# A change to a kernel

A Trainium2 kernel in raw Bass. Each change is traced through the code before it is run; then its result is given, and at the end why.

## The inputs

The reference program's inputs, by name, type and shape:

~~~text
x: float32 [32, 32, 128]
ctx_1024: float32 [32, 257, 128]
L0_xattn_wq: float32 [128, 128]
L0_xattn_bq: float32 [128]
L0_xattn_wk: float32 [128, 128]
L0_xattn_bk: float32 [128]
L0_xattn_wv: float32 [128, 128]
L0_xattn_bv: float32 [128]
L0_xattn_wo: float32 [128, 128]
L0_xattn_bo: float32 [128]
L0_attn_WA: float32 [128, 128]
L0_attn_WB: float32 [128, 128]
L0_attn_WAf: float32 [128, 128]
L0_attn_WBf: float32 [128, 128]
L0_attn_w1: float32 [1, 128]
L0_attn_w2: float32 [1, 128]
L0_attn_b: float32 [1]
L0_attn_Wc: float32 [1, 128]
L0_ffn_gate_kernel: float32 [128, 8]
L0_ffn_w0: float32 [8, 128, 512]
L0_ffn_w1: float32 [8, 128, 512]
L0_ffn_wo: float32 [8, 512, 128]
~~~

## The kernel

This version passes the check below. Parts that the changes do not touch are left out, as marked.

~~~python
from contextlib import ExitStack
import concourse.bass as bass
from concourse import mybir
F32 = mybir.dt.float32
F32R = mybir.dt.float32r
BF16 = mybir.dt.bfloat16
I32 = mybir.dt.int32
U32 = mybir.dt.uint32
ALU = mybir.AluOpType
ACT = mybir.ActivationFunctionType
AX = mybir.AxisListType
B, SQ, D = 32, 32, 128
SKV = 257
KEYS = 256
H, HD = 16, 8
G, J = 4, 4
TOK = B * SQ
NT = TOK // 128
BPT = 128 // SQ
E, F, FC = 8, 512, 4
HALF = TOK // 2
HT = NT // 2
TOPK = 2
SLOT_TILES = (TOPK * TOK + E * 127) // 128
# ... lines 25 to 31 stand in the diff
V_BQ, V_BK, V_BV, V_W1, V_W2, V_B = (slice(n, n + 1) for n in range(6))
K_BUFS, V_BUFS, CTX_BUFS = 3, 4, 3
def build(nc, x, ctx_keys, ctx_last, weights, vectors, rows, gate, w01, wo, out):
    with ExitStack() as stack:
        def sb(name, shape, dt=F32):
            return stack.enter_context(nc.sbuf_tensor(name, shape, dt))
        def sem(name):
            return stack.enter_context(nc.semaphore(name))
        x_tok = sb("x_tok", [128, NT, D])
        x1_tok = sb("x1_tok", [128, NT, D])
        x2_tok = sb("x2_tok", [128, NT, D])
        w_sb = sb("w_sb", [128, 6 * D])
        vec_sb = sb("vec_sb", [128, 6])
        row_sb = sb("row_sb", [128, 1, D])
        gate_sb = sb("gate_sb", [128, E])
        last_sb = sb("last_sb", [128, B])
        ident = sb("ident", [128, 128])
# ... lines 49 to 54 left out
        norm_ft = sb("norm_ft", [128, TOK])
# ... lines 56 to 62 left out
        q_ft = sb("q_ft", [128, TOK])
# ... lines 64 to 75 left out
        o_ft = sb("o_ft", [128, TOK])
# ... lines 77 to 80 left out
        att_ft = sb("att_ft", [128, TOK])
# ... lines 82 to 84 left out
        u_x1 = sb("u_x1", [128, NT, D])
        gamma = sb("gamma", [128, NT])
        top = sb("top", [128, NT, 8])
        top_at = sb("top_at", [128, NT, 8], U32)
        top_d = sb("top_d", [128, NT])
        pick = sb("pick", [128, TOPK, NT, E])
        chosen = sb("chosen", [128, NT, E], BF16)
        before = sb("before", [128, 128], BF16)
        ones = sb("ones", [128, 128], BF16)
        expert_before = sb("expert_before", [128, E, E])
        tile_starts = sb("tile_starts", [128, E])
        tile_no = sb("tile_no", [128, SLOT_TILES])
        square = sb("square", [128, E, E])
        n_tiles = sb("n_tiles", [128, E])
        first_tile = sb("first_tile", [128, E])
        end_tile = sb("end_tile", [128, E])
        slot = sb("slot", [128, NT, E])
# ... lines 102 to 133 stand in the diff
        kv_bank = bank[6]
        o_bank = bank[7]
        x_in = [sem(f"x_in{n}") for n in range(2)]
        w_in, vec_in, row_in, gate_in, last_in = (
            sem(n) for n in ("w_in", "vec_in", "row_in", "gate_in", "last_in"))
        ctx_in = [sem(f"ctx_in{n}") for n in range(CTX_BUFS)]
        expert_in, table_stored = sem("expert_in"), sem("table_stored")
        slot_in = [sem(f"slot_in{n}") for n in range(SLOT_BUFS)]
        y_stored = [sem(f"y_stored{n}") for n in range(Y_BUFS)]
        plane_in = [sem(f"plane_in{n}") for n in range(2 * TOPK)]
        first_added, sum_ready, out_done = sem("first_added"), sem("sum_ready"), sem("out_done")
        kv_done, k_ready, k_last_ready, v_ready, qbd_ready = (
            sem(n) for n in ("kv_done", "k_ready", "k_last_ready", "v_ready", "qbd_ready"))
        scores_done, max_ready, probs_ready, pt_done, pt0_ready, pt1_ready = (
            sem(n) for n in ("scores_done", "max_ready", "probs_ready", "pt_done", "pt0_ready", "pt1_ready"))
        last_kept, pv_done, o_masked_ready, o_half_ready, o_added = (
            sem(n) for n in ("last_kept", "pv_done", "o_masked_ready", "o_half_ready", "o_added"))
        masks_ready, scales_ready, scale_rows_ready, spread_done, spread_read, att_ready = (
            sem(n) for n in ("masks_ready", "scales_ready", "scale_rows_ready", "spread_done", "spread_read", "att_ready"))
# ... lines 153 to 159 stand in the diff
        consts_ready, xbo_ready, blocks_ready = (
            sem(n) for n in ("consts_ready", "xbo_ready", "blocks_ready"))
        var_ready, norm_turned = sem("var_ready"), sem("norm_turned")
        shift_ready, rstd_ready = sem("shift_ready"), sem("rstd_ready")
        normed = [sem(f"normed{n}") for n in range(2)]
        norm_ft_ready = [sem(f"norm_ft_ready{n}") for n in range(2)]
        kl_done, kl_ready, q_done, q_ready, wo_done = (
            sem(n) for n in ("kl_done", "kl_ready", "q_done", "q_ready", "wo_done"))
        turn_gate_ready, mix_done, xf_ready, xb_ready, edges_ready, mix_turned, gamma_ready, u_x1_ready = (
            sem(n) for n in ("turn_gate_ready", "mix_done", "xf_ready", "xb_ready", "edges_ready", "mix_turned",
# ... lines 170 to 179 stand in the diff
        def half(n):
            return slice(n * HALF, (n + 1) * HALF)
        def half_tiles(n):
            return slice(n * HT, (n + 1) * HT)
        def half_batches(n):
            return slice(n * B // 2, (n + 1) * B // 2)
        def mixed(n, t):
            return bank[(6, 4)[n] + t // 2][:, (D + 1) * (t % 2):(D + 1) * (t % 2 + 1)]
        def y_stores(s):
            return 16 * (s // Y_BUFS + 1)
        def slot_loads(s):
            return 16 * (s // SLOT_BUFS + 1)
        @block.sync
        def _(sp):
            for n in range(2):
                sp.dma_start(x_tok[:, half_tiles(n), :], x[half(n), :].rearrange("(t p) d -> p t d", p=128)
                             ).then_inc(x_in[n], 16)
            sp.dma_start(w_sb[:], weights).then_inc(w_in, 16)
            sp.dma_start(vec_sb[:], vectors).then_inc(vec_in, 16)
            sp.dma_start(last_sb[:], ctx_last).then_inc(last_in, 16)
            for i in range(CTX_BUFS):
# ... lines 201 to 208 stand in the diff
                if i >= CTX_BUFS:
                    sp.wait_ge(kv_done, BPT * (i - CTX_BUFS + 1))
                    sp.dma_start(ctx_sb[i % CTX_BUFS][:], ctx_keys[:, BPT * i:BPT * (i + 1), :]
# ... lines 212 to 223 stand in the diff
                for c in range(TOPK):
                    sp.dma_start(planes_sb[:, c, half_tiles(n), :],
                                 planes[TOK * c:TOK * (c + 1), :].rearrange("(p t) d -> p t d", t=NT)[:, half_tiles(n), :]
                                 ).then_inc(plane_in[TOPK * n + c], 16)
            for n in range(2):
                sp.wait_ge(sum_ready, n + 1)
                sp.dma_start(out[half(n), :].rearrange("(t p) d -> p t d", p=128), planes_sb[:, 1, half_tiles(n), :]
                             ).then_inc(out_done, 16)
            sp.wait_ge(out_done, 16 * 2)
        @block.gpsimd
        def _(pool):
            steps = [0]
            def own(ins):
                steps[0] += 1
                ins.then_inc(pool_step, 1)
                pool.wait_ge(pool_step, steps[0])
            def inverse_roots(nth):
                pool.wait_ge(var_ready, 2 * nth - 1)
                first = slice(0, HT)
                own(pool.tensor_tensor(rstd[:, first], var_eps[:, first], minus_half[:, first], ALU.pow))
                pool.tensor_tensor(shift[:], minus_mean[:], rstd[:, first], ALU.mult).then_inc(shift_ready, 1)
                pool.wait_ge(var_ready, 2 * nth)
                second = slice(HT, NT)
                pool.tensor_tensor(rstd[:, second], var_eps[:, second], minus_half[:, second], ALU.pow
                                   ).then_inc(rstd_ready, 1)
            own(pool.memset(minus_half[:], -0.5))
            inverse_roots(1)
            own(pool.memset(ident[:], 0.0))
            pool.affine_select(out=ident[:], in_=ident[:], compare_op=ALU.not_equal, fill=1.0, base=0,
                               pattern=[[-1, 128]], channel_multiplier=1).then_inc(consts_ready, 1)
            own(pool.memset(head_block[:], 1.0))
            own(pool.affine_select(out=head_block[:], in_=head_block[:], compare_op=ALU.is_ge, fill=0.0,
                                   base=0, pattern=[[-HD, H]], channel_multiplier=1))
            pool.affine_select(out=head_block[:], in_=head_block[:], compare_op=ALU.is_ge, fill=0.0,
                               base=HD - 1, pattern=[[HD, H]], channel_multiplier=-1).then_inc(blocks_ready, 1)
            own(pool.memset(head_rows[:], 1.0))
            own(pool.affine_select(out=head_rows[:], in_=head_rows[:], compare_op=ALU.is_ge, fill=0.0,
                                   base=0, pattern=[[-SQ, J], [0, HD]], channel_multiplier=1))
            pool.affine_select(out=head_rows[:], in_=head_rows[:], compare_op=ALU.is_ge, fill=0.0,
                               base=SQ - 1, pattern=[[SQ, J], [0, HD]], channel_multiplier=-1).then_inc(blocks_ready, 1)
# ... lines 264 to 280 stand in the diff
            pool.memset(ones[:], 1.0).then_inc(consts_ready, 1)
            own(pool.memset(before[:], 1.0))
            own(pool.memset(expert_before[:], 1.0))
            pool.affine_select(out=before[:], in_=before[:], compare_op=ALU.is_gt, fill=0.0, base=0,
                               pattern=[[1, 128]], channel_multiplier=-1).then_inc(consts_ready, 1)
            pool.affine_select(out=expert_before[:], in_=expert_before[:], compare_op=ALU.is_gt, fill=0.0,
                               base=0, pattern=[[1, E], [-1, E]], channel_multiplier=0).then_inc(consts_ready, 1)
            def side_constants():
                pool.wait_ge(vec_in, 16)
                for m in range(2):
                    pool.tensor_copy(turn_gate[m][:, 0:D], ident[:])
                    pool.tensor_copy(turn_gate[m][:, D:D + 1], vec_sb[:, (V_W1, V_W2)[m]])
                pool.memset(turn_gate[2][:, D:D + 1], 0.0)
                pool.tensor_scalar(turn_gate[2][:, 0:D], ident[:], -1.0, None, ALU.mult).then_inc(turn_gate_ready, 1)
                pool.wait_ge(row_in, 16)
                for n in range(2):
                    pool.wait_ge(x_in[n], 16)
                pool.tensor_tensor(x1_tok[:], x_tok[:], row_sb[:, 0, :].unsqueeze(1).to_broadcast([128, NT, D]),
                                   ALU.add).then_inc(xbo_ready, 1)
# ... lines 300 to 303 left out
            def queries(i):
                if i >= 2:
                    pool.wait_ge(scores_done, G * BPT * (i - 1))
                shape = [128, BPT, J, SQ]
                pool.tensor_tensor(qbd_sb[i % 2][:],
                                   q_ft[:, tile(i)].rearrange("p (k q) -> p k q", q=SQ).unsqueeze(2).to_broadcast(shape),
                                   head_mask[:].unsqueeze(1).unsqueeze(3).to_broadcast(shape), ALU.mult
# ... lines 311 to 314 left out
            def add_heads(b):
                pool.wait_ge(o_masked_ready, b + 1)
                m, h = o_masked[b % 2], o_half[b % 2]
                pool.tensor_tensor(h[:], m[:, 0:2, :], m[:, 2:4, :], ALU.add).then_inc(o_half_ready, 1)
                pool.wait_ge(o_half_ready, b + 1)
                pool.tensor_tensor(o_ft[:, SQ * b:SQ * (b + 1)], h[:, 0, :], h[:, 1, :], ALU.add).then_inc(o_added, 1)
            def spread_scales(i):
# ... lines 322 to 324 left out
                shape = [128, 2 * BPT * G, SQ]
                pool.tensor_tensor(scale_rows[:].rearrange("p s k g q -> p (s k g) q"),
                                   scales[:].rearrange("p s n -> p (s n)").unsqueeze(2).to_broadcast(shape),
                                   query_ident[:].unsqueeze(1).to_broadcast(shape), ALU.mult).then_inc(scale_rows_ready, 1)
# ... lines 329 to 340 left out
                if 1 <= b <= B:
                    keep_last(b - 1)
                if b >= 3:
                    add_heads(b - 3)
                if b % BPT == 1 and b > BPT:
                    spread_scales(b // BPT - 1)
                if b == 2:
                    side_constants()
            inverse_roots(2)
            u = norm_ft[:].rearrange("p (b q) -> p b q", q=SQ)
            for n in range(2):
                b = half_batches(n)
                pool.wait_ge(norm_ft_ready[n], 2)
                pool.tensor_copy(xf_ft[:, b, 0:1], u[:, b, 0:1])
                pool.tensor_copy(xb_ft[:, b, SQ - 1:SQ], u[:, b, SQ - 1:SQ]).then_inc(edges_ready, 1)
            for n in range(2):
# ... lines 357 to 377 stand in the diff
            last_row = pool.to_reg(TOPK * TOK - 1)
# ... lines 379 to 389 stand in the diff
            def normalise(nth, src, dst):
                act.wait_ge(shift_ready, nth)
                for t in range(HT):
                    last = act.activation(dst[:, t, :], src[:, t, :], ACT.Identity, scale=rstd[:, t:t + 1],
                                          bias=shift[:, t:t + 1])
                last.then_inc(normed[0], 1)
            def features(nth, src_bank):
                act.wait_ge(norm_turned, 2 * nth - 1)
                act.activation(norm_ft[:, half(0)], src_bank[:], ACT.Copy).then_inc(norm_ft_ready[0], 1)
            act.wait_ge(pool_step, 1)
            act.activation(table_loader[:], minus_half[:, 0:1], ACT.Exp)
            act.wait_ge(vec_in, 16)
            act.wait_ge(kl_done, 1)
            act.activation(k_last[:], kv_bank[:, 0:B], ACT.Identity, bias=vec_sb[:, V_BK])
            act.activation(v_last[:], kv_bank[:, B:2 * B], ACT.Copy).then_inc(kl_ready, 1)
            normalise(1, x_tok, norm_tok)
# ... lines 406 to 427 left out
                if b + 1 < B:
                    keys(b + 1)
                if b >= 2:
                    turned(b - 2)
                if b < B:
                    softmax(b)
            normalise(2, x1_tok, norm_tok)
            features(2, bank[4])
            for n in range(2):
                act.wait_ge(mix_done, 2 * n + 1)
                act.activation(xf_ft[:, half_batches(n), 1:SQ], bank[n][:].rearrange("p (b q) -> p b q", q=SQ)[:, :, 1:SQ],
                               ACT.Copy).then_inc(xf_ready, 1)
            for n in range(2):
                act.wait_ge(mix_turned, n + 1)
                for m in range(2):
                    gate_columns = bank[(6, 4)[n] + m][:, 0:2 * (D + 1)].rearrange("p (t c) -> p t c", c=D + 1)[:, :, D]
# ... lines 444 to 455 stand in the diff
                if s >= 2:
                    act.wait_ge(up_half_done, s - 1)
                act.activation(slot_ft[s % 2][:], bank[7][:, 0:128], ACT.Copy).then_inc(slot_ft_ready, 1)
            def gate_weights(s):
                expert = act.value_load(tile_expert[0:1, s:s + 1], min_val=0, max_val=E - 1)
                if s >= 2:
                    act.wait_ge(gate_half_done, s - 1)
                act.activation(w01_now[s % 2][:, 0, :], w01_sb[:, bass.ds(expert, 1), 0, :].rearrange("p e f -> p (e f)"),
                               ACT.Copy).then_inc(gate_w_ready, 1)
            act.wait_ge(expert_in, 32 * E)
            act.wait_ge(tile_expert_ready, 1)
            gate_weights(0)
            slot_features(0)
            for s in range(SLOT_TILES):
                if s + 1 < SLOT_TILES:
                    slot_features(s + 1)
# ... lines 472 to 475 left out
                if s + 1 < SLOT_TILES:
                    gate_weights(s + 1)
        @block.tensor
        def _(pe):
# ... lines 480 to 482 left out
            def turn(nth, n, src, dst):
                pe.wait_ge(normed[n], nth)
                for t in range(HT):
                    last = pe.transpose(dst[:, tile(t)], src[:, HT * n + t, :], ident[:])
                last.then_inc(norm_turned, 1)
# ... lines 488 to 548 left out
            for n in range(2):
                turn(1, n, norm_tok, bank[4 + n])
# ... lines 551 to 576 left out
            for n in range(2):
                turn(2, n, norm_tok, bank[4 + n])
            for n in range(2):
                pe.wait_ge(norm_ft_ready[n], 2)
                for m in range(2):
                    pe.matmul(bank[2 * m + n][:], w_sb[:, (W_B, W_BF)[m]], norm_ft[:, half(n)],
                              start=True, stop=True).then_inc(mix_done, 1)
            pe.wait_ge(turn_gate_ready, 1)
            for n in range(2):
                pe.wait_ge(xf_ready, n + 1)
                pe.wait_ge(xb_ready, n + 1)
                pe.wait_ge(edges_ready, n + 1)
                for t in range(HT):
                    b = slice(BPT * (HT * n + t), BPT * (HT * n + t + 1))
                    tokens = (xf_ft[:, b, :].rearrange("p b q -> p (b q)"), xb_ft[:, b, :].rearrange("p b q -> p (b q)"),
                              norm_ft[:, tile(HT * n + t)])
                    for m in range(3):
                        last = pe.matmul(mixed(n, t), tokens[m], turn_gate[m][:], start=(m == 0), stop=(m == 2))
                last.then_inc(mix_turned, 1)
# ... lines 596 to 602 stand in the diff
                    last = pe.matmul(bank[2 + n][:, E * t:E * (t + 1)], norm_ft[:, tile(HT * n + t)], gate_sb[:],
                                     start=True, stop=True)
                last.then_inc(logits_done, 1)
            pe.wait_ge(chosen_ready, 1)
            pe.wait_ge(consts_ready, 10)
            for t in range(NT):
                last = pe.matmul(bank[7][:, 128:128 + E], ones[:], chosen[:, t, :], start=(t == 0),
                                 stop=(t == NT - 1))
            last.then_inc(ranks_done, 1)
            pe.matmul(bank[6][:, 0:NT * E], before[:], chosen[:].rearrange("p t e -> p (t e)"),
                      start=True, stop=False, skip_group_check=True)
            for t in range(1, NT):
                last = pe.matmul(bank[6][:, t * E:NT * E], ones[:],
                                 chosen[:, 0:NT - t, :].rearrange("p t e -> p (t e)"),
                                 start=False, stop=(t == NT - 1), skip_group_check=True)
            last.then_inc(ranks_done, 1)
            pe.wait_ge(row_in_tile_ready, 2)
# ... lines 620 to 629 stand in the diff
                    pe.wait_ge(slot_ft_ready, s)
                pe.transpose(bank[7][:, 0:128], slot_sb[s % SLOT_BUFS][:, 0:D], ident[:]).then_inc(slot_turned, 1)
            def half_hidden(s, m):
                if m == 0:
                    pe.wait_ge(slot_ft_ready, s + 1)
                pe.wait_ge((gate_w_ready, up_w_ready)[m], s + 1)
                if s >= 2:
                    pe.wait_ge((silu_ready, hid_ready)[m], s - 1)
                for c in range(FC):
                    last = pe.matmul(bank[2 * m + s % 2][:, tile(c)], w01_now[s % 2][:, m, tile(c)], slot_ft[s % 2][:],
                                     start=True, stop=True)
                last.then_inc((gate_half_done, up_half_done)[m], 1)
            def project(s):
                pe.wait_ge(hid_ready, s + 1)
                if s >= 1:
                    pe.wait_ge(y_ready, s)
                for c in range(FC):
                    last = pe.matmul(bank[5][:, 0:D], hid_ft[s % 2][:, c, :],
                                     wo_sb[:, bass.ds(expert[s], 1), c, :].rearrange("p e d -> p (e d)"),
                                     start=(c == 0), stop=(c == FC - 1))
                last.then_inc(y_done, 1)
            pe.wait_ge(tile_expert_ready, 1)
# ... lines 652 to 657 left out
            for s in range(SLOT_TILES):
                half_hidden(s, 0)
                if s + 1 < SLOT_TILES:
                    load_expert(s + 1)
                if s + 1 < SLOT_TILES:
# ... lines 663 to 666 left out
            project(SLOT_TILES - 1)
        @block.vector
        def _(dve):
            steps = [0]
            def own(ins):
                steps[0] += 1
                ins.then_inc(dve_step, 1)
                dve.wait_ge(dve_step, steps[0])
            def statistics(n, src):
                for t in range(HT * n, HT * (n + 1)):
                    last = dve.bn_stats(stats[:, t, :], src[:, t, :])
                own(last)
                for t in range(HT * n, HT * (n + 1)):
                    last = dve.bn_aggr(mean_var[:, t, :], stats[:, t, :])
                own(last)
                if n == 0:
                    dve.tensor_scalar(minus_mean[:], mean_var[:, 0:HT, 0], -1.0, None, ALU.mult)
                dve.tensor_scalar(var_eps[:, half_tiles(n)], mean_var[:, half_tiles(n), 1], EPS, None, ALU.add
                                  ).then_inc(var_ready, 1)
            def normalise(nth, src, dst):
                dve.wait_ge(rstd_ready, nth)
                for t in range(HT, NT):
                    last = dve.tensor_scalar(dst[:, t, :], src[:, t, :], mean_var[:, t, 0:1],
                                             rstd[:, t:t + 1], ALU.subtract, ALU.mult)
                last.then_inc(normed[1], 1)
# ... lines 692 to 697 left out
            normalise(1, x_tok, norm_tok)
            dve.wait_ge(blocks_ready, 1)
            dve.tensor_reduce(head_mask[:], head_block[:].rearrange("p (g j) -> p j g", j=J), AX.X, ALU.add
                              ).then_inc(masks_ready, 1)
            dve.wait_ge(consts_ready, 1)
            dve.tensor_reduce(query_ident[:], ident[:].rearrange("p (j q) -> p q j", q=SQ), AX.X, ALU.add
# ... lines 704 to 706 left out
            for n in range(2):
                dve.wait_ge(q_done, n + 1)
                dve.tensor_scalar(q_ft[:, half(n)], bank[n][:], vec_sb[:, V_BQ], Q_SCALE, ALU.add, ALU.mult
# ... lines 710 to 725 left out
            def take_output(b):
# ... lines 727 to 731 left out
                shape = [128, J, SQ]
                dve.tensor_tensor(o_masked[b % 2][:], o_bank[:, 0:128].rearrange("p (j q) -> p j q", q=SQ),
                                  head_mask[:].unsqueeze(2).to_broadcast(shape), ALU.mult).then_inc(o_masked_ready, 1)
            def scale_tile(i):
# ... lines 736 to 738 left out
                own(dve.reciprocal(scales[:, 0, :], sum_last[:, 0, BPT * i:BPT * (i + 1), :].rearrange("p k g -> p (k g)")))
                dve.tensor_tensor(scales[:, 1, :], scales[:, 0, :],
                                  sum_last[:, 1, BPT * i:BPT * (i + 1), :].rearrange("p k g -> p (k g)"), ALU.mult
                                  ).then_inc(scales_ready, 1)
            def finish_tile(i):
                dve.wait_ge(spread_done, i + 1)
                dve.wait_ge(kl_ready, 1)
                shape = [128, BPT, SQ]
                dve.tensor_tensor(last_part[:].rearrange("p (k q) -> p k q", q=SQ),
                                  o_bank[:, 256:384].rearrange("p (k q) -> p k q", q=SQ),
                                  v_last[:, BPT * i:BPT * (i + 1)].unsqueeze(2).to_broadcast(shape), ALU.mult)
                dve.wait_ge(o_added, BPT * (i + 1))
                dve.tensor_tensor(keys_part[:], o_bank[:, 128:256], o_ft[:, tile(i)], ALU.mult).then_inc(spread_read, 1)
                dve.wait_ge(spread_read, i + 1)
                dve.scalar_tensor_tensor(out=att_ft[:, tile(i)], in0=last_part[:], scalar=vec_sb[:, V_BV],
                                         in1=keys_part[:], op0=ALU.add, op1=ALU.add).then_inc(att_ready, 1)
# ... lines 755 to 770 left out
            for n in range(2):
                dve.wait_ge(wo_done, n + 1)
                part = x1_tok[:, half_tiles(n), :].rearrange("p t d -> p (t d)")
                own(dve.tensor_tensor(part, bank[2 + n][:], part, ALU.add))
                statistics(n, x1_tok)
            normalise(2, x1_tok, norm_tok)
            features(2, bank[5])
            for n in range(2):
                dve.wait_ge(mix_done, 2 * n + 2)
                dve.tensor_copy(xb_ft[:, half_batches(n), 0:SQ - 1],
                                bank[2 + n][:].rearrange("p (b q) -> p b q", q=SQ)[:, :, 1:SQ]).then_inc(xb_ready, 1)
            for n in range(2):
                dve.wait_ge(gamma_ready, n + 1)
                dve.wait_ge(u_x1_ready, n + 1)
                for t in range(HT):
                    last = dve.scalar_tensor_tensor(out=x2_tok[:, HT * n + t, :], in0=mixed(n, t)[:, 0:D],
                                                    scalar=gamma[:, HT * n + t:HT * n + t + 1],
                                                    in1=u_x1[:, HT * n + t, :], op0=ALU.mult, op1=ALU.add)
# ... lines 789 to 795 stand in the diff
                logits = bank[2 + n][:, 0:HT * E].rearrange("p (t e) -> p t e", e=E)
                for t in range(HT * n, HT * (n + 1)):
                    last = dve.max(top[:, t, :], logits[:, t % HT, :])
                own(last)
                dve.tensor_tensor(top_d[:, half_tiles(n)], top[:, half_tiles(n), 0], top[:, half_tiles(n), 1],
                                  ALU.subtract).then_inc(top_ready, 1)
                for t in range(HT * n, HT * (n + 1)):
                    last = dve.max_index(top_at[:, t, :], top[:, t, :], logits[:, t % HT, :])
            own(last)
            dve.wait_ge(consts_ready, 10)
            te = [128, NT, E]
            for c in range(TOPK):
                last = dve.tensor_tensor(pick[:, c, :, :], expert_no[:].unsqueeze(1).to_broadcast(te),
                                         top_at[:, :, c:c + 1].to_broadcast(te), ALU.is_equal)
            own(last)
            dve.tensor_tensor(chosen[:], pick[:, 0, :, :], pick[:, 1, :, :], ALU.add).then_inc(chosen_ready, 1)
            ee = [128, E, E]
            dve.wait_ge(ranks_done, 1)
            own(dve.tensor_tensor(square[:], bank[7][:, 128:128 + E].unsqueeze(2).to_broadcast(ee),
                                  tile_starts[:].unsqueeze(1).to_broadcast(ee), ALU.is_gt))
            own(dve.tensor_reduce(n_tiles[:], square[:], AX.X, ALU.add))
            own(dve.tensor_tensor(square[:], n_tiles[:].unsqueeze(1).to_broadcast(ee), expert_before[:], ALU.mult))
            own(dve.tensor_reduce(first_tile[:], square[:], AX.X, ALU.add))
            dve.wait_ge(ranks_done, 2)
            own(dve.scalar_tensor_tensor(out=slot[:], in0=first_tile[:].unsqueeze(1).to_broadcast(te),
                                         scalar=128.0, in1=bank[6][:, 0:NT * E].rearrange("p (t e) -> p t e", e=E),
                                         op0=ALU.mult, op1=ALU.add))
            for c in range(TOPK):
                last = dve.tensor_tensor(pick[:, c, :, :], pick[:, c, :, :], slot[:], ALU.mult)
            own(last)
# ... lines 826 to 842 stand in the diff
                                  end_tile[0:1, :].unsqueeze(1).to_broadcast(se), ALU.is_ge))
# ... lines 844 to 852 stand in the diff
                    dve.wait_ge(up_half_done, s - 1)
                dve.tensor_copy(w01_now[s % 2][:, 1, :], w01_sb[:, bass.ds(expert, 1), 1, :].rearrange("p e f -> p (e f)")
# ... lines 855 to 873 stand in the diff
                if s >= 2:
                    dve.wait_ge(y_done, s - 1)
                dve.tensor_tensor(hid_ft[s % 2][:].rearrange("p c r -> p (c r)"), silu_sb[s % 2][:], bank[2 + s % 2][:],
                                  ALU.mult).then_inc(hid_ready, 1)
                if s >= 1:
                    weigh_output(s - 1)
            weigh_output(SLOT_TILES - 1)
            for n in range(2):
                t = half_tiles(n)
                dve.wait_ge(plane_in[TOPK * n], 16)
                dve.tensor_tensor(planes_sb[:, 0, t, :], planes_sb[:, 0, t, :], x2_tok[:, t, :], ALU.add
                                  ).then_inc(first_added, 1)
                dve.wait_ge(first_added, n + 1)
                dve.wait_ge(plane_in[TOPK * n + 1], 16)
                dve.tensor_tensor(planes_sb[:, 1, t, :], planes_sb[:, 1, t, :], planes_sb[:, 0, t, :], ALU.add
                                  ).then_inc(sum_ready, 1)
def kernel(**inputs):
# ... lines 891 to 895 left out
    arrays = {
        "x": a["x"].reshape(TOK, D),
# ... lines 898 to 910 left out
    args = [nc.dram_tensor(name, v.shape, mybir.dt.from_np(v.dtype), kind="ExternalInput").ap()
            for name, v in arrays.items()]
    out = nc.dram_tensor("out", (TOK, D), F32, kind="ExternalOutput").ap()
# ... lines 914 to 916 left out
~~~

## The check

Each version is built for the chip and then run in the instruction-level simulator with its race detector on. The run must end, and the outputs must be finite and agree with the reference within bounds. A version can fail by a data race, a semaphore race, a deadlock, NaN or inf, wrong values, a read of memory that it has not written, or a refusal by the build. The simulator fills memory that was never written with NaN and refuses most reads of bytes that still belong to an earlier tile. The race detector takes semaphore waits and drains, with what follows from them, as order. Queue order serves between TensorE's matmuls and transposes, except in the row-tile case below; on another engine it does not order a compute instruction's write after an earlier compute instruction's read, whatever the distance. It also counts as data races, when nothing orders them, two engines on one PSUM bank and 32-partition quadrant, reads included; two matmuls from different row tiles of one tiling mode into one bank and quadrant; and two Pool instructions in which different Q7 cores both read or both write the same 16 partitions, the cores being counted from each operand's start partition. A wait on an engine's compute instruction covers its earlier compute instructions. Most reads of SBUF or PSUM bytes last written under another tensor's name are refused, padding included.

## Change 1, to the kernel above

~~~diff
--- before.py
+++ after.py
@@ -25,7 +25,7 @@
 SLOT_BUFS = 6
 Y_BUFS = 4
 TABLE_ROWS = TOPK * TOK
-ROW = D + 2
+W_PARTS = 3
 EPS = 1e-5
 Q_SCALE = float(HD) ** -0.5
 W_Q, W_K, W_V, W_O, W_B, W_BF = (slice(n * D, (n + 1) * D) for n in range(6))
@@ -102,32 +102,35 @@
         slot_of = sb("slot_of", [128, TOPK, NT])
         slot_at = sb("slot_at", [128, TOPK, NT], U32)
         slot_tile = sb("slot_tile", [128, TOPK, NT], U32)
-        slot_in_tile = sb("slot_in_tile", [128, TOPK, NT], U32)
-        row_back = sb("row_back", [128, 2, TOPK, NT])
-        slot_nos = sb("slot_nos", [128, 128])
+        slot_in_tile = sb("slot_in_tile", [128, TOPK, NT])
+        row_no = sb("row_no", [128, 2, TOPK, NT])
+        slot_nos = sb("slot_nos", [128, 128], BF16)
         in_tile = sb("in_tile", [128, TOPK, NT, SLOT_TILES])
-        row_in_tile = sb("row_in_tile", [128, 2, TOPK * NT, SLOT_TILES], BF16)
+        row_in_tile = sb("row_in_tile", [128, TOPK, NT, 2, SLOT_TILES], BF16)
+        w_tok = sb("w_tok", [128, TOPK, NT])
+        w_rest = sb("w_rest", [128, W_PARTS - 1, TOPK, NT])
+        w_part = sb("w_part", [128, W_PARTS, TOPK, NT], BF16)
+        w_in_tile = sb("w_in_tile", [128, TOPK, NT, W_PARTS, SLOT_TILES], BF16)
         at_slot = sb("at_slot", [128, TOPK * NT, 128], BF16)
         slot_row = sb("slot_row", [128, SLOT_TILES], U32)
+        slot_token = sb("slot_token", [128, SLOT_TILES], U32)
+        slot_w = sb("slot_w", [128, SLOT_TILES])
         tile_after = sb("tile_after", [1, SLOT_TILES, E])
         tile_expert_f = sb("tile_expert_f", [1, SLOT_TILES])
         tile_expert = sb("tile_expert", [1, SLOT_TILES], I32)
-        rows_tok = sb("rows_tok", [128, NT, TOPK, ROW])
-        empty_row = sb("empty_row", [128, ROW])
+        rows_tok = sb("rows_tok", [128, NT, D])
         w01_sb = sb("w01_sb", [128, E, 2, F])
         wo_sb = sb("wo_sb", [128, E, FC, D])
         table_loader = sb("table_loader", [128, 1])
-        slot_sb = [sb(f"slot_sb{n}", [128, ROW]) for n in range(SLOT_BUFS)]
-        slot_meta = sb("slot_meta", [128, SLOT_TILES, 2])
+        slot_sb = [sb(f"slot_sb{n}", [128, D]) for n in range(SLOT_BUFS)]
         slot_ft = [sb(f"slot_ft{n}", [128, 128]) for n in range(2)]
         silu_sb = [sb(f"silu_sb{n}", [128, F]) for n in range(2)]
         w01_now = [sb(f"w01_now{n}", [128, 2, F]) for n in range(2)]
         hid_ft = [sb(f"hid_ft{n}", [128, FC, 128]) for n in range(2)]
         y_sb = [sb(f"y_sb{n}", [128, D]) for n in range(Y_BUFS)]
-        y_row = [sb(f"y_row{n}", [128, 1], U32) for n in range(Y_BUFS)]
         planes_sb = sb("planes_sb", [128, TOPK, NT, D])
         planes = nc.dram_tensor("planes", (TOPK * TOK, D), F32).ap()
-        table = nc.dram_tensor("table", (TABLE_ROWS + 1, ROW), F32).ap()
+        table = nc.dram_tensor("table", (TOK, D), F32).ap()
         bank = [stack.enter_context(nc.psum_tensor(f"bank{n}", [128, 512], F32)) for n in range(8)]
         s_bank = bank[0:4]
         pt_bank = bank[4:6]
@@ -153,7 +156,6 @@
         slot_turned, slot_ft_ready, gate_half_done, up_half_done, silu_ready, hid_ready = (
             sem(n) for n in ("slot_turned", "slot_ft_ready", "gate_half_done", "up_half_done",
                              "silu_ready", "hid_ready"))
-        meta_kept = sem("meta_kept")
         gate_w_ready, up_w_ready, y_done, y_ready = (
             sem(n) for n in ("gate_w_ready", "up_w_ready", "y_done", "y_ready"))
         pool_step, dve_step = sem("pool_step"), sem("dve_step")
@@ -170,10 +172,11 @@
                              "gamma_ready", "u_x1_ready"))
         logits_done, top_ready, top_w_ready, chosen_ready, ranks_done = (
             sem(n) for n in ("logits_done", "top_ready", "top_w_ready", "chosen_ready", "ranks_done"))
-        empty_ready, twin_ready, tile_expert_ready, x2_ready = (
-            sem(n) for n in ("empty_ready", "twin_ready", "tile_expert_ready", "x2_ready"))
-        in_tile_ready, row_in_tile_ready, at_slot_ready, slot_row_done, slot_row_ready = (
-            sem(n) for n in ("in_tile_ready", "row_in_tile_ready", "at_slot_ready", "slot_row_done", "slot_row_ready"))
+        tile_expert_ready, x2_ready = sem("tile_expert_ready"), sem("x2_ready")
+        row_in_tile_ready, at_slot_ready, slot_row_done, slot_row_ready = (
+            sem(n) for n in ("row_in_tile_ready", "at_slot_ready", "slot_row_done", "slot_row_ready"))
+        w_in_tile_ready, slot_w_done, slot_w_ready = (
+            sem(n) for n in ("w_in_tile_ready", "slot_w_done", "slot_w_ready"))
         block = stack.enter_context(nc.Block())
         def tile(t):
             return slice(t * 128, (t + 1) * 128)
@@ -201,8 +204,6 @@
                 sp.dma_start(ctx_sb[i][:], ctx_keys[:, BPT * i:BPT * (i + 1), :]).then_inc(ctx_in[i], 16)
             sp.dma_start(row_sb[:], rows.partition_broadcast(128)).then_inc(row_in, 16)
             sp.dma_start(gate_sb[:], gate).then_inc(gate_in, 16)
-            sp.wait_ge(empty_ready, 1)
-            sp.dma_start(table[TABLE_ROWS:TABLE_ROWS + 1, :], empty_row[0:1, :]).then_inc(table_stored, 16)
             sp.dma_start(w01_sb[:, 0, :, :], w01[0]).then_inc(expert_in, 16)
             sp.dma_start(wo_sb[:, 0, :, :], wo[0]).then_inc(expert_in, 16)
             for i in range(1, B // BPT):
@@ -212,12 +213,10 @@
                                  ).then_inc(ctx_in[i % CTX_BUFS], 16)
                 sp.dma_start(w01_sb[:, i, :, :], w01[i]).then_inc(expert_in, 16)
                 sp.dma_start(wo_sb[:, i, :, :], wo[i]).then_inc(expert_in, 16)
-            for c in range(TOPK):
-                if c == 1:
-                    sp.wait_ge(twin_ready, 2)
-                sp.wait_ge(top_w_ready, c + 1)
-                sp.dma_start(table[TOK * c:TOK * (c + 1), :].rearrange("(t p) r -> p t r", p=128),
-                             rows_tok[:, :, c, :]).then_inc(table_stored, 16)
+            for n in range(2):
+                sp.wait_ge(normed[n], 3)
+                sp.dma_start(table.rearrange("(p t) d -> p t d", t=NT)[:, half_tiles(n), :], rows_tok[:, half_tiles(n), :]
+                             ).then_inc(table_stored, 16)
             for s in range(SLOT_TILES - Y_BUFS, SLOT_TILES):
                 sp.wait_ge(y_stored[s % Y_BUFS], y_stores(s))
             for n in range(2):
@@ -264,17 +263,13 @@
             pool.wait_ge(last_in, 16)
             pool.iota(expert_no[:], [[1, E]], base=0, channel_multiplier=0,
                       allow_small_or_imprecise_dtypes=True).then_inc(consts_ready, 1)
-            own(pool.memset(empty_row[:], 0.0))
-            pool.memset(empty_row[:, D + 1:ROW], float(TOPK * TOK)).then_inc(empty_ready, 1)
-            pool.iota(rows_tok[:, :, :, D + 1], [[1, NT], [TOK, TOPK]], base=0, channel_multiplier=NT,
+            pool.iota(row_no[:, 0, :, :], [[TOK, TOPK], [0, NT]], base=-TABLE_ROWS, channel_multiplier=NT,
                       allow_small_or_imprecise_dtypes=True).then_inc(consts_ready, 1)
             pool.iota(tile_starts[:], [[128, E]], base=0, channel_multiplier=0,
                       allow_small_or_imprecise_dtypes=True).then_inc(consts_ready, 1)
             pool.iota(tile_no[:], [[1, SLOT_TILES]], base=0, channel_multiplier=0,
                       allow_small_or_imprecise_dtypes=True).then_inc(consts_ready, 1)
-            pool.iota(row_back[:, 0, :, :], [[-TOK, TOPK], [-128, NT]], base=TABLE_ROWS - 128, channel_multiplier=0,
-                      allow_small_or_imprecise_dtypes=True)
-            pool.iota(row_back[:, 1, :, :], [[0, TOPK], [0, NT]], base=128, channel_multiplier=-1,
+            pool.iota(row_no[:, 1, :, :], [[0, TOPK], [1, NT]], base=0, channel_multiplier=0,
                       allow_small_or_imprecise_dtypes=True).then_inc(consts_ready, 1)
             pool.iota(slot_nos[:], [[1, 128]], base=0, channel_multiplier=0,
                       allow_small_or_imprecise_dtypes=True).then_inc(consts_ready, 1)
@@ -357,21 +352,11 @@
                 t = half_tiles(n)
                 pool.tensor_tensor(u_x1[:, t, :], norm_tok[:, t, :], x1_tok[:, t, :], ALU.add).then_inc(u_x1_ready, 1)
             inverse_roots(3)
-            for n in range(2):
-                t = half_tiles(n)
-                pool.wait_ge(normed[n], 3)
-                pool.tensor_copy(rows_tok[:, t, 1, 0:D], rows_tok[:, t, 0, 0:D]).then_inc(twin_ready, 1)
             def gather(s):
                 pool.indirect_dma_start(slot_sb[s % SLOT_BUFS][:], None, table,
-                                        bass.IndirectOffsetOnAxis(slot_row[:, s:s + 1], 0)
+                                        bass.IndirectOffsetOnAxis(slot_token[:, s:s + 1], 0)
                                         ).then_inc(slot_in[s % SLOT_BUFS], 16)
-            pool.wait_ge(in_tile_ready, 1)
-            ne = [128, TOPK, NT, SLOT_TILES]
-            for part in range(2):
-                pool.tensor_tensor(row_in_tile[:, part, :, :].rearrange("p (c t) s -> p c t s", c=TOPK), in_tile[:],
-                                   row_back[:, part, :, :].unsqueeze(3).to_broadcast(ne), ALU.mult
-                                   ).then_inc(row_in_tile_ready, 1)
-            pool.wait_ge(table_stored, 16 * (TOPK + 1))
+            pool.wait_ge(table_stored, 16 * 2)
             pool.wait_ge(slot_row_ready, 1)
             for s in range(SLOT_BUFS):
                 gather(s)
@@ -379,11 +364,10 @@
             for s in range(SLOT_TILES):
                 pool.wait_ge(y_ready, s + 1)
                 pool.indirect_dma_start(
-                    planes, bass.IndirectOffsetOnAxis(y_row[s % Y_BUFS][:], 0), y_sb[s % Y_BUFS][:], None,
+                    planes, bass.IndirectOffsetOnAxis(slot_row[:, s:s + 1], 0), y_sb[s % Y_BUFS][:], None,
                     bounds_check=last_row, oob_is_err=False).then_inc(y_stored[s % Y_BUFS], 16)
                 if s + SLOT_BUFS < SLOT_TILES:
                     pool.wait_ge(slot_turned, s + 1)
-                    pool.wait_ge(meta_kept, s + 1)
                     gather(s + SLOT_BUFS)
         @block.scalar
         def _(act):
@@ -444,12 +428,11 @@
                     last = act.activation(gamma[:, HT * n + 2 * m:HT * n + 2 * m + 2], gate_columns, ACT.Sigmoid,
                                           bias=vec_sb[:, V_B])
                 last.then_inc(gamma_ready, 1)
-            normalise(3, x2_tok, rows_tok[:, :, 0, 0:D])
+            normalise(3, x2_tok, rows_tok)
             features(3, bank[0])
             act.wait_ge(top_ready, 2)
             for c in range(TOPK):
-                act.activation(rows_tok[:, :, c, D], top_d[:], ACT.Sigmoid,
-                               scale=1.0 - 2.0 * c).then_inc(top_w_ready, 1)
+                act.activation(w_tok[:, c, :], top_d[:], ACT.Sigmoid, scale=1.0 - 2.0 * c).then_inc(top_w_ready, 1)
             act.activation(table_loader[:], minus_half[:, 0:1], ACT.Silu)
             def slot_features(s):
                 act.wait_ge(slot_turned, s + 1)
@@ -596,7 +579,7 @@
             pe.wait_ge(gate_in, 16)
             keep_clock_up(5, bank[3])
             for n in range(2):
-                turn(3, n, rows_tok[:, :, 0, 0:D], bank[n])
+                turn(3, n, rows_tok, bank[n])
             for n in range(2):
                 pe.wait_ge(norm_ft_ready[n], 3)
                 for t in range(HT):
@@ -620,10 +603,16 @@
             for n in range(TOPK * NT):
                 if n % NT == 0:
                     pe.wait_ge(at_slot_ready, n // NT + 1)
-                for part in range(2):
-                    last = pe.matmul(bank[5][:, 0:SLOT_TILES], at_slot[:, n, :], row_in_tile[:, part, n, :],
-                                     start=(n == 0 and part == 0), stop=(n == TOPK * NT - 1 and part == 1))
+                for k in range(2):
+                    last = pe.matmul(bank[5][:, 0:SLOT_TILES], at_slot[:, n, :], row_in_tile[:, n // NT, n % NT, k, :],
+                                     start=(n == 0 and k == 0), stop=(n == TOPK * NT - 1 and k == 1))
             last.then_inc(slot_row_done, 1)
+            pe.wait_ge(w_in_tile_ready, W_PARTS)
+            for n in range(TOPK * NT):
+                for k in range(W_PARTS):
+                    last = pe.matmul(bank[4][:, 0:SLOT_TILES], at_slot[:, n, :], w_in_tile[:, n // NT, n % NT, k, :],
+                                     start=(n == 0 and k == 0), stop=(n == TOPK * NT - 1 and k == W_PARTS - 1))
+            last.then_inc(slot_w_done, 1)
             def turn_slots(s):
                 pe.wait_ge(slot_in[s % SLOT_BUFS], slot_loads(s))
                 if s >= 1:
@@ -789,7 +778,7 @@
                 last.then_inc(x2_ready, 1)
                 dve.wait_ge(x2_ready, n + 1)
                 statistics(n, x2_tok)
-            normalise(3, x2_tok, rows_tok[:, :, 0, 0:D])
+            normalise(3, x2_tok, rows_tok)
             features(3, bank[1])
             for n in range(2):
                 dve.wait_ge(logits_done, n + 1)
@@ -826,17 +815,28 @@
             own(dve.tensor_reduce(slot_of[:], pick[:], AX.X, ALU.add))
             own(dve.tensor_copy(slot_at[:], slot_of[:]))
             dve.tensor_scalar(slot_tile[:], slot_at[:], 7, None, ALU.logical_shift_right)
-            own(dve.tensor_scalar(slot_in_tile[:], slot_at[:], 127, None, ALU.bitwise_and))
+            own(dve.tensor_scalar(slot_tile[:], slot_at[:], 7, None, ALU.logical_shift_right))
+            own(dve.scalar_tensor_tensor(out=slot_in_tile[:], in0=slot_tile[:], scalar=-128.0, in1=slot_of[:],
+                                         op0=ALU.mult, op1=ALU.add))
             ne = [128, TOPK, NT, SLOT_TILES]
-            dve.tensor_tensor(in_tile[:], slot_tile[:].unsqueeze(3).to_broadcast(ne),
-                              tile_no[:].unsqueeze(1).unsqueeze(1).to_broadcast(ne), ALU.is_equal).then_inc(in_tile_ready, 1)
-            for c in range(TOPK):
-                shape = [128, NT, 128]
-                dve.tensor_tensor(at_slot[:, NT * c:NT * (c + 1), :], slot_in_tile[:, c, :].unsqueeze(2).to_broadcast(shape),
-                                  slot_nos[:].unsqueeze(1).to_broadcast(shape), ALU.is_equal).then_inc(at_slot_ready, 1)
+            own(dve.tensor_tensor(in_tile[:], slot_tile[:].unsqueeze(3).to_broadcast(ne),
+                                  tile_no[:].unsqueeze(1).unsqueeze(1).to_broadcast(ne), ALU.is_equal))
+            for k in range(2):
+                dve.tensor_tensor(row_in_tile[:, :, :, k, :], in_tile[:],
+                                  row_no[:, k, :, :].unsqueeze(3).to_broadcast(ne), ALU.mult).then_inc(row_in_tile_ready, 1)
+            for n in range(TOPK * NT):
+                ins = dve.tensor_scalar(at_slot[:, n, :], slot_nos[:], slot_in_tile[:, n // NT, n % NT:n % NT + 1], None,
+                                        ALU.is_equal)
+                if n % NT == NT - 1:
+                    ins.then_inc(at_slot_ready, 1)
+            dve.wait_ge(top_w_ready, TOPK)
+            own(dve.tensor_copy(w_part[:, 0, :, :], w_tok[:]))
+            own(dve.tensor_tensor(w_rest[:, 0, :, :], w_tok[:], w_part[:, 0, :, :], ALU.subtract))
+            own(dve.tensor_copy(w_part[:, 1, :, :], w_rest[:, 0, :, :]))
+            own(dve.tensor_tensor(w_rest[:, 1, :, :], w_rest[:, 0, :, :], w_part[:, 1, :, :], ALU.subtract))
             dve.wait_ge(slot_row_done, 1)
-            dve.tensor_scalar(slot_row[:], bank[5][:, 0:SLOT_TILES], -1.0, float(TABLE_ROWS), ALU.mult, ALU.add
-                              ).then_inc(slot_row_ready, 1)
+            own(dve.tensor_scalar(slot_row[:], bank[5][:, 0:SLOT_TILES], float(TABLE_ROWS), None, ALU.add))
+            dve.tensor_scalar(slot_token[:], slot_row[:], TOK - 1, None, ALU.bitwise_and).then_inc(slot_row_ready, 1)
             se = [1, SLOT_TILES, E]
             own(dve.tensor_tensor(end_tile[:], first_tile[:], n_tiles[:], ALU.add))
             own(dve.tensor_tensor(tile_after[:], tile_no[0:1, 0:SLOT_TILES].unsqueeze(2).to_broadcast(se),
@@ -844,9 +844,10 @@
             own(dve.tensor_reduce(tile_expert_f[:], tile_after[:], AX.X, ALU.add))
             dve.tensor_scalar(tile_expert[:], tile_expert_f[:], float(E - 1), None, ALU.min
                               ).then_inc(tile_expert_ready, 1)
-            def keep_meta(s):
-                dve.wait_ge(slot_in[s % SLOT_BUFS], slot_loads(s))
-                dve.tensor_copy(slot_meta[:, s, :], slot_sb[s % SLOT_BUFS][:, D:ROW]).then_inc(meta_kept, 1)
+            own(dve.tensor_copy(w_part[:, 2, :, :], w_rest[:, 1, :, :]))
+            for k in range(W_PARTS):
+                dve.tensor_tensor(w_in_tile[:, :, :, k, :], in_tile[:], w_part[:, k, :, :].unsqueeze(3).to_broadcast(ne),
+                                  ALU.mult).then_inc(w_in_tile_ready, 1)
             def up_weights(s):
                 expert = dve.value_load(tile_expert[0:1, s:s + 1], min_val=0, max_val=E - 1)
                 if s >= 2:
@@ -855,19 +856,18 @@
                                 ).then_inc(up_w_ready, 1)
             def weigh_output(s):
                 dve.wait_ge(y_done, s + 1)
-                dve.wait_ge(meta_kept, s + 1)
                 if s >= Y_BUFS:
                     dve.wait_ge(y_stored[s % Y_BUFS], y_stores(s - Y_BUFS))
-                dve.tensor_copy(y_row[s % Y_BUFS][:], slot_meta[:, s, 1:2])
-                dve.tensor_scalar(y_sb[s % Y_BUFS][:], bank[5][:, 0:D], slot_meta[:, s, 0:1], None,
+                dve.tensor_scalar(y_sb[s % Y_BUFS][:], bank[5][:, 0:D], slot_w[:, s:s + 1], None,
                                   ALU.mult).then_inc(y_ready, 1)
             dve.wait_ge(expert_in, 32 * E)
             dve.wait_ge(tile_expert_ready, 1)
             up_weights(0)
-            keep_meta(0)
+            dve.wait_ge(slot_w_done, 1)
+            dve.tensor_copy(slot_w[:], bank[4][:, 0:SLOT_TILES]).then_inc(slot_w_ready, 1)
+            dve.wait_ge(slot_w_ready, 1)
             for s in range(SLOT_TILES):
                 if s + 1 < SLOT_TILES:
-                    keep_meta(s + 1)
                     up_weights(s + 1)
                 dve.wait_ge(silu_ready, s + 1)
                 dve.wait_ge(up_half_done, s + 1)
~~~

### Trace

1. The diff, hunk by hunk.
 - Constants: `ROW` goes, `W_PARTS = 3` comes.
 - Buffers: `row_back`, `empty_row`, `slot_meta` and `y_row` go. `row_no`, `w_tok`, `w_rest`, `w_part`, `w_in_tile`, `slot_token` and `slot_w` come. `slot_in_tile` becomes F32, `slot_nos` BF16, `rows_tok` [128, NT, D], and `table` (TOK, D).
 - Semaphores: `meta_kept`, `empty_ready`, `twin_ready` and `in_tile_ready` go. `w_in_tile_ready`, `slot_w_done` and `slot_w_ready` come.
 - Sync queue: the empty row store goes; two table stores by half, after `normed[n]` 3.
 - Pool: new iotas; twin copies and `row_in_tile` products go; gather by `slot_token`, scatter by `slot_row`.
 - ACT: `w_tok` holds the sigmoids.
 - PE: new indices into `row_in_tile`; a second one-hot sum in bank 4.
 - DVE: the slot arithmetic, `at_slot`, weight parts, `slot_w`; `keep_meta` goes.

2. Does the constant count still reach 10? Pool increments `consts_ready` for ident 1, `expert_no` 2, first `row_no` 3, `tile_starts` 4, `tile_no` 5, second `row_no` 6, `slot_nos` 7, `ones` 8, `before` 9, `expert_before` 10. DVE's `dve.wait_ge(consts_ready, 10)` stands ahead of every read of `row_no` and `slot_nos`, so both are written first.

3. Are the row numbers exact in BF16? `row_no[:, 0]` is -2048 + 1024c + 8p, running from -2048 to -8 in multiples of 8; divided by 8 the magnitude is at most 256, which fits eight significant bits. `row_no[:, 1]` is t, 0 to 7. A filled slot sums to row - 2048, and `slot_row` adds 2048: c=1, p=127, t=7 gives -8 + 7 + 2048 = 2047. An empty slot gives 2048, above `last_row` 2047, so the scatter drops it; its token is 2048 & 1023 = 0, a legal gather row.

4. Do table and planes agree? `table.rearrange("(p t) d -> p t d", t=NT)` puts partition p, tile t at row 8p + t, which is `slot_token`. Planes are read with the same `(p t)` view, TOK rows per c. The values match.

5. Is the table complete before gather? ACT writes `rows_tok` tiles 0 to 3 and reaches `normed[0]` 3; DVE writes tiles 4 to 7 and reaches `normed[1]` 3. Each store waits on its own half. Pool waits `table_stored` at 32, the full count of two DMAs of 16. By the Trainium skill's DMA page a full count means all data landed. Closed.

6. Do the removed waits leave a slot unguarded? `slot_sb` is now read only by the PE transpose; the refill waits `slot_turned` s+1. `y_sb` keeps `y_stored`: s=4 waits `y_stores(0)` = 16. `slot_row` has one column per s and is never overwritten, so dropping `y_row` needs no new wait.

7. The DVE slot arithmetic, in order:
 `own(dve.tensor_copy(slot_at[:], slot_of[:]))`
 `dve.tensor_scalar(slot_tile[:], slot_at[:], 7, None, ALU.logical_shift_right)`
 `own(dve.tensor_scalar(slot_tile[:], slot_at[:], 7, None, ALU.logical_shift_right))`
 The first of the two shifts is a context line, still present; the hunk's count of 28 new lines includes it. Both write all of `slot_tile`, on all partitions. The first has no increment, and no wait stands between them. The `own` of the second orders only what follows. Does any semaphore order the two writes? The last wait before both is the `own` on `slot_at`; the next comes after the second write. None does.

8. Does anything else order them? The check counts semaphore waits and drains as order, and grants queue order between TensorE's matmuls and transposes, except in the row-tile case. It names write-after-read as not ordered on other engines and does not name write-after-write. The Trainium skill's Vector page says the drain is a start-to-start gap and not a visibility fence. The printed code uses `own` for other close rewrites, such as `square`. Equal values do not remove the pair of accesses. In the old code the second instruction wrote `slot_in_tile`, a different buffer, so this pair is new. Finding: two unordered writes to the same SBUF bytes.

9. The rest of that chain. `slot_in_tile` = slot - 128·tile is an exact small integer after an `own`. `in_tile` is owned before its products. The 16 `at_slot` instructions take an F32 [128, 1] pointer scalar, and increments fall at n = 7 and 15, giving 1 and 2 as PE waits. `w_part[0]`, `w_rest[0]`, `w_part[1]`, `w_rest[1]` and `w_part[2]` are each owned before their reader, and `w_tok` is waited for with `top_w_ready` 2. Three BF16 parts carry an FP32 weight closely.

10. Is there a cycle? PE finishes `slot_row_done`, then waits `w_in_tile_ready` 3. DVE waits `slot_row_done`, then produces those three products, and only later waits `slot_w_done`. ACT's `w_tok` needs only `top_ready` 2, which DVE gives earlier. PE's `turn_slots` needs gathers, which need `slot_row_ready`, given before the `w_in_tile` products. No cycle appears in the printed lines.

11. Bank 4. Its earlier readers are ACT's `gate_columns` and DVE's `mixed(1, t)` for n = 1. DVE waits `gamma_ready` before reading those, and PE waits `chosen_ready` afterwards, so both are ordered ahead of the new matmuls. The single group has `start` only at n=0, k=0. DVE reads `slot_w` after `slot_w_done`. `half_hidden` uses banks 0 to 3, `project` 5 and transposes 7. Lines 652 to 657 and 663 to 666 are left out and are not relied on. In bank 5, project 0 waits `hid_ready`, which follows DVE's `slot_row` read.

12. Operand legality. BF16 matmul operands are paired alike: `at_slot` with `row_in_tile` or `w_in_tile`. DVE takes at most one tensor input from PSUM, pointer scalars not counted. `slot_token` masks an owned U32 buffer. `rows_tok` shrinks from 16640 to 4096 bytes per partition, far more than the additions, so space is not at risk.

13. Weighing. Numerics, counts, slots and banks all close. The leftover `slot_tile` shift stands, met on every schedule because nothing orders the pair. The remaining doubt is whether the detector lets Vector queue order serve for write after write, which the stated rules do not grant. The forecast is a data race on `slot_tile`.

Verdict before the run: it fails with a data race (chance of passing: 27 in 100).

### Result

The version failed with a data race.

~~~text
RaceCondition: Single-core race (core 0)
WRITE(slot_tile) without proper synchronization with prior op WRITE(slot_tile) which is DVE instruction #383, but this WRITE is only synchronized with DVE instructions through #382.
Prior Instruction I-5283 : DVE TensorScalarPtr wait:S[dve_step]>=34 out=[dt.uint32@slot_tile_set:[[16, 128], [1, 16]]] in=[dt.uint32@slot_at_set:[[16, 128], [1, 16]], 7] op0=AluOpType.logical_shift_right reverse0=False op1=AluOpType.bypass reverse1=False apply_transpose=False is_tensor_scalar_addr=False is_scalar_tensor_tensor=False is_tensor_tensor_scan=False negate_second_output=False 
Current Instruction I-5284 : DVE TensorScalarPtr out=[dt.uint32@slot_tile_set:[[16, 128], [1, 16]]] in=[dt.uint32@slot_at_set:[[16, 128], [1, 16]], 7] op0=AluOpType.logical_shift_right reverse0=False op1=AluOpType.bypass reverse1=False apply_transpose=False is_tensor_scalar_addr=False is_scalar_tensor_tensor=False is_tensor_tensor_scan=False negate_second_output=False  update:S[dve_step]++1
~~~

## Trying a fix

Step 7 found this fault and step 8 weighed it. The message's prior write, I-5283, DVE instruction #383, is the bare shift into `slot_tile`; I-5284 is the `own` shift, synchronized only through #382. A repair must leave one owned write, so the redundant bare line goes.

~~~diff
--- before.py
+++ after.py
@@ -815,5 +815,4 @@
             own(dve.tensor_reduce(slot_of[:], pick[:], AX.X, ALU.add))
             own(dve.tensor_copy(slot_at[:], slot_of[:]))
-            dve.tensor_scalar(slot_tile[:], slot_at[:], 7, None, ALU.logical_shift_right)
             own(dve.tensor_scalar(slot_tile[:], slot_at[:], 7, None, ALU.logical_shift_right))
             own(dve.scalar_tensor_tensor(out=slot_in_tile[:], in0=slot_tile[:], scalar=-128.0, in1=slot_of[:],
~~~

One shift remains, after the `own` on `slot_at` and with its own increment and wait, so `slot_tile` has a single write before its readers. The removed line carried no increment, hence no count moves and no buffer grows. The risk left is a second fault behind the first: the bank 4 reuse, the bank 5 handover or the weight parts, all of which close in the printed lines. A pass is likely. Chance of passing: 85 in 100.

The patched version passed the check.

The run confirms that the bare shift was the fault. The patch cures it: one owned write remains, the program computes the same values, and it gives up no overlap and no part of the change. The try's "A repair must leave one owned write" is too strict: an `own` on the first shift as well would also have ordered the pair, but the deletion also drops a needless instruction. The forecast's "all of which close in the printed lines" is too strong for bank 4, since `pt_bank` also covers it and its uses are left out. The patched version was not run on a chip.

## Why change 1 failed

The deciding rule comes from the message: Vector queue order does not serve between two writes of the same bytes. Before the change the bare shift's neighbour wrote another buffer.

On a chip (not run) only the checker objects: the code has both instructions compute the same values from the same `slot_at`, and the reader waits for the second, whose completion covers the first.

The trace in hindsight. Step 7 decided it, by noticing that the bare shift survives as a context line; step 13 left open whether queue order serves for two Vector writes, and the message settles that it does not.

Step 12 is false: "`rows_tok` shrinks from 16640". The old shape [128, NT, TOPK, ROW] gives 8 × 2 × 130 × 4 = 8320 bytes per partition. The fall to 4096 frees 4224, against 2680 for the six added buffers (`row_no` only takes the size of `row_back`), so the space conclusion holds.

Step 11 is false in "Its earlier readers are": ACT's `features(2, bank[4])` also reads that bank, earlier and ordered by `norm_ft_ready`. No second fault showed: the patched version passes the check.

To carry over. When an instruction is replaced by an awaited form of itself, check in the diff's context lines that the old form is gone; two Vector writes of the same bytes with neither a wait nor a drain to order them are reported as a race even when their values are equal.
